# A change to a kernel

A Trainium2 kernel in Tile. Each change is traced through the code before it is run; then its result is given, and at the end why.

## The inputs

From the reference program:

~~~python
kernel_name = 'mk_adj_resnorm_d2_adj_512_c753b2'
def setup_inputs(seed: int = 0):
    np.random.seed(seed)
    _w = jnp.asarray
    def _rec_inputs():
        import jax
        import jax.numpy as jnp
        _gk = jax.random.key(seed)
        x = 7.22e-05 + 1 * jax.random.normal(jax.random.fold_in(_gk, 1), (128, 128, 512), jnp.float32)
        _w = (1.0 + jnp.arange(128, dtype=jnp.float32)) ** -0.5
        _w = _w / _w.mean()
        _pij = jnp.clip(0.03125 * _w[:, None] * _w[None, :], 0.0, 1.0)
        _a = jax.random.uniform(jax.random.fold_in(_gk, 2), (128, 128, 128)) < _pij
        adj = _a.astype(jnp.int32)
        return x, adj
    x, adj = _rec_inputs()
    def _L0_gnn_setup():
        import jax, jax.numpy as jnp
        import numpy as np
        EMBED_DIM = 512
        N_HEADS = 8
        HEAD_DIM = EMBED_DIM // N_HEADS
        NEG_INF = -1000000000.0
        key = jax.random.key(seed)
        ks = jax.random.split(key, 10)
        bs, n_agents = (64, 256)
        inputs = jax.random.normal(ks[0], (bs, n_agents, EMBED_DIM), dtype=jnp.float32)
        adj = jax.random.randint(ks[1], (bs, n_agents, n_agents), 0, 2, dtype=jnp.int32)
        s = 1.0 / np.sqrt(EMBED_DIM)
        Wq = jax.random.normal(ks[2], (EMBED_DIM, EMBED_DIM), dtype=jnp.float32) * s
        Wk = jax.random.normal(ks[3], (EMBED_DIM, EMBED_DIM), dtype=jnp.float32) * s
        Wv = jax.random.normal(ks[4], (EMBED_DIM, EMBED_DIM), dtype=jnp.float32) * s
        Wo = jax.random.normal(ks[5], (EMBED_DIM, EMBED_DIM), dtype=jnp.float32) * s
        bq = jnp.zeros((EMBED_DIM,), jnp.float32)
        bk = jnp.zeros((EMBED_DIM,), jnp.float32)
        bv = jnp.zeros((EMBED_DIM,), jnp.float32)
        bo = jnp.zeros((EMBED_DIM,), jnp.float32)
        return {'inputs': inputs, 'adj': adj, 'Wq': Wq, 'bq': bq, 'Wk': Wk, 'bk': bk, 'Wv': Wv, 'bv': bv, 'Wo': Wo, 'bo': bo}
    _L0_gnn_all = _L0_gnn_setup()
    _L0_gnn_in = {k: v for k, v in _L0_gnn_all.items() if k in ('Wq', 'bq', 'Wk', 'bk', 'Wv', 'bv', 'Wo', 'bo', )}
    del _L0_gnn_all
    def _L1_gnn_setup():
        import jax, jax.numpy as jnp
        import numpy as np
        ALPHA = 0.2
        def _leaky(x):
            return jnp.where(x >= 0, x, ALPHA * x)
        key = jax.random.key(seed)
        k1, k2, k3, k4 = jax.random.split(key, 4)
        B, N, F_in, F_out = (4, 2048, 512, 512)
        h = jax.random.normal(k1, (B, N, F_in), dtype=jnp.float32)
        W = jax.random.normal(k2, (F_in, F_out), dtype=jnp.float32) * 0.05
        a = jax.random.normal(k3, (2 * F_out, 1), dtype=jnp.float32) * 0.05
        adj = jax.random.randint(k4, (B, N, N), 0, 2, dtype=jnp.int32)
        return {'h': h, 'W': W, 'a': a, 'adj': adj}
    _L1_gnn_all = _L1_gnn_setup()
    _L1_gnn_in = {k: v for k, v in _L1_gnn_all.items() if k in ('W', 'a', )}
    del _L1_gnn_all
    return {
        "x": x,
        "adj": adj,
        "L0_gnn_Wq": _L0_gnn_in["Wq"],
        "L0_gnn_bq": _L0_gnn_in["bq"],
        "L0_gnn_Wk": _L0_gnn_in["Wk"],
        "L0_gnn_bk": _L0_gnn_in["bk"],
        "L0_gnn_Wv": _L0_gnn_in["Wv"],
        "L0_gnn_bv": _L0_gnn_in["bv"],
        "L0_gnn_Wo": _L0_gnn_in["Wo"],
        "L0_gnn_bo": _L0_gnn_in["bo"],
        "L1_gnn_W": _L1_gnn_in["W"],
        "L1_gnn_a": _L1_gnn_in["a"],
    }
~~~

## The kernel

This version passes the check below.

~~~python
from contextlib import ExitStack
import concourse.bass as bass
import concourse.tile as tile
from concourse import mybir
from concourse.masks import make_identity
from concourse._compat import with_exitstack
F32 = mybir.dt.float32
BF16 = mybir.dt.bfloat16
I32 = mybir.dt.int32
AF = mybir.ActivationFunctionType
ALU = mybir.AluOpType
AX = mybir.AxisListType
PSUM = bass.MemoryType.PSUM
H = 8
GROUP = 4
EPS = 1e-5
ALPHA = 0.2
BIG = -1e30
@with_exitstack
def kernel_body(
    ctx: ExitStack,
    tc: tile.TileContext,
    x: bass.AP,
    adj: bass.AP,
    Wq: bass.AP,
    bq: bass.AP,
    Wk: bass.AP,
    bk: bass.AP,
    Wv: bass.AP,
    bv: bass.AP,
    Wo: bass.AP,
    bo: bass.AP,
    W1: bass.AP,
    a1: bass.AP,
    out: bass.AP,
):
    nc = tc.nc
    B, P, D = x.shape
    assert P == 128 and B % GROUP == 0 and D == 4 * P
    NC = D // P
    HD = D // H
    HALF = D // 2
    QSCALE = 1.0 / float(HD) ** 0.5
    const = ctx.enter_context(tc.tile_pool(name="const", bufs=1))
    big = ctx.enter_context(tc.tile_pool(name="big", bufs=2))
    work = ctx.enter_context(tc.tile_pool(name="work", bufs=1))
    small = ctx.enter_context(tc.tile_pool(name="small", bufs=3))
    dram = ctx.enter_context(tc.tile_pool(name="dram", bufs=3, space=bass.MemoryType.DRAM))
    ps_mm = ctx.enter_context(tc.tile_pool(name="ps_mm", bufs=5, space=PSUM))
    ps_st = ctx.enter_context(tc.tile_pool(name="ps_st", bufs=1, space=PSUM))
    def psum(name):
        return ps_mm.tile([P, D], F32, name=name, tag="mm")
    ident = const.tile([P, P], F32, name="ident")
    make_identity(nc, ident)
    mhalf = const.tile([P, 1], F32, name="mhalf")
    nc.gpsimd.memset(mhalf, -0.5)
    b_rows = small.tile([2 * NC, P], F32, name="b_rows", tag="e", bufs=1)
    b_cols = const.tile([P, 2, NC], F32, name="b_cols")
    def turn_biases():
        p_b = psum("p_b")
        nc.tensor.transpose(p_b[:, : 2 * NC], b_rows, ident[: 2 * NC, : 2 * NC])
        nc.vector.tensor_scalar_mul(b_cols[:, 0, :], p_b[:, :NC], QSCALE)
        nc.vector.tensor_copy(b_cols[:, 1, :], p_b[:, NC : 2 * NC])
    def load_blocks(w, columns, queue, spread_rows=True, only=None):
        for o, t in enumerate(columns):
            if only not in (None, o):
                continue
            if spread_rows:
                rows = w.rearrange("(q k c i) (o f) -> o q i k c f", q=4, k=2, c=2, o=2)
                for q in range(4):
                    queue.dma_start(t[32 * q : 32 * q + 32, :, :, :HALF], rows[o, q])
            else:
                rows = w.rearrange("(k c p) (o f) -> o k p c f", k=2, c=2, o=2)
                for k in range(2):
                    queue.dma_start(t[:, k, :, :HALF], rows[o, k])
    PLACE = (0, 1, 3, 6, 2, 5, 4)
    def right_blocks(t):
        return [
            lambda: nc.vector.tensor_sub(t[2], t[2], t[0]),
            lambda: nc.vector.tensor_sub(t[5], t[3], t[2]),
            lambda: nc.vector.tensor_sub(t[4], t[5], t[0]),
            lambda: nc.vector.tensor_sub(t[6], t[1], t[5]),
        ]
    def places(w):
        return [w[:, n] for n in range(7)]
    def columns(w):
        return w[:, 0:2], w[:, 2:4]
    wq = const.tile([P, 7, 2, HALF], F32, name="wq")
    wk = const.tile([P, 7, 2, HALF], F32, name="wk")
    wo = const.tile([P, 7, 2, HALF], F32, name="wo")
    w1 = const.tile([P, 7, 2, HALF + 1], F32, name="w1")
    wv = dram.tile([7, P, 2, HALF], F32, name="wv", bufs=1)
    bo_b = const.tile([P, D], F32, name="bo_b")
    def load_wv():
        tiles = [big.tile([P, 2, 2, HALF], F32, name="wv_t", tag="v", bufs=3) for _ in range(3)]
        tiles.append(work.tile([P, 2, 2, HALF], F32, name="wv_t", tag="paT"))
        t = [tiles[n // 2][:, n % 2] for n in range(7)]
        load_blocks(Wv, tiles[:2], nc.sync)
        def write(n):
            return lambda: nc.sync.dma_start(wv[n], t[PLACE[n]])
        ops = right_blocks(t)
        return [write(0)] + ops + [write(n) for n in (4, 5, 1, 6, 3, 2)]
    def load_bias():
        nc.sync.dma_start(bo_b, bo.partition_broadcast(P))
        return [lambda: nc.vector.tensor_sub(bo_b[:, HALF:], bo_b[:, HALF:], bo_b[:, :HALF])]
    def load_w1():
        load_blocks(W1, columns(w1), nc.sync)
        a_b = work.tile([P, 2, D], F32, name="a_b", tag="x1T")
        nc.sync.dma_start(
            a_b.rearrange("p s f -> p (s f)"),
            a1.rearrange("f o -> (f o)").partition_broadcast(P),
        )
        sums = small.tile([P, 2, 2, 2, 2], F32, name="wa", bufs=1)
        def dots(k, o, c):
            def run():
                for s in range(2):
                    scr = work.tile([P, HALF], F32, name="wa_scr", tag="x1S")
                    nc.vector.scalar_tensor_tensor(
                        scr,
                        w1[:, 2 * o + k, c, :HALF],
                        1.0,
                        a_b[:, s, o * HALF : (o + 1) * HALF],
                        op0=ALU.mult,
                        op1=ALU.mult,
                        accum_out=sums[:, s, k, o, c : c + 1],
                    )
            return run
        def last_column(k, o):
            def run():
                for c in range(2):
                    nc.vector.tensor_add(
                        w1[:, 2 * o + k, c, HALF:],
                        sums[:, o, k, 0, c : c + 1],
                        sums[:, o, k, 1, c : c + 1],
                    )
            return run
        every = [(k, o) for k in range(2) for o in range(2)]
        ops = [dots(k, o, c) for k, o in every for c in range(2)]
        return ops + [last_column(k, o) for k, o in every] + right_blocks(places(w1))
    X, XT, XS, Q, K, V, MF, OT, X1T, X1, WH = ({} for _ in range(11))
    def spread(src):
        z = work.tile([P, 4, P], F32, name="xz", bufs=3)
        block = src.rearrange("(a i) (q e) -> q i a e", i=32, q=4)
        for q in range(4):
            nc.sync.dma_start(z[32 * q : 32 * q + 32], block[q])
        return z
    def transpose_blocks(dst, z):
        nc.vector.transpose(
            dst.rearrange("p c (a i) -> p a c i", i=32),
            z.rearrange("p a (c i) -> p a c i", i=32),
        )
    def load_x(b):
        X[b] = spread(x[b])
    def load_residual(b):
        X1[b] = work.tile([P, D], F32, name="x1", bufs=7)
        nc.sync.dma_start(X1[b], x[b])
    def transpose_x(b):
        g, j = divmod(b, GROUP)
        if j == 0:
            XT[g] = big.tile([P, NC, GROUP * P], F32, name="xT")
        transpose_blocks(XT[g][:, :, j * P : (j + 1) * P], X.pop(b))
    def sum_x(g):
        sums = big.tile([P, 3, 2, 2 * P], F32, name="xS")
        XS[g], ops = left_blocks(XT[g], sums)
        return lambda: [op() for op in ops]
    def left_blocks(xT, sums):
        xt = xT.rearrange("p (i c) (h t) -> p i h c t", i=2, h=2)
        a11, a12, a21, a22 = (xt[:, i, h] for h in range(2) for i in range(2))
        ops = [
            lambda: nc.gpsimd.tensor_add(sums[:, 0], a21, a22),
            lambda: nc.gpsimd.tensor_sub(sums[:, 1], sums[:, 0], a11),
            lambda: nc.gpsimd.tensor_sub(sums[:, 2], a11, a21),
            lambda: nc.gpsimd.tensor_sub(a21, a12, sums[:, 1]),
        ]
        return (a11, a12, a21, a22, sums[:, 0], sums[:, 1], sums[:, 2]), ops
    ORDER = (
        ("p1", "t0"),
        ("p5",),
        ("p6", "t2"),
        ("p2", "c11"),
        ("p7", "t3", "c22"),
        ("p4", "c21"),
        ("p3", "c12"),
    )
    def strassen(bank, multiply, read, add):
        p, t = {}, {}
        def product(role, n, start=False):
            def run():
                if start:
                    p[role] = bank(role)
                multiply(p[role], n, start)
            return run
        def copy(name, o):
            def run():
                t[name] = read(name, p["y"], o)
            return run
        def block(h, o, role, name=None):
            return lambda: add(h, o, p[role], t.get(name))
        return {
            "p1": product("y", 0, True),
            "t0": copy("t0", 0),
            "p5": product("w", 4, True),
            "p6": product("y", 5),
            "t2": copy("t2", 1),
            "p2": product("x", 1, True),
            "c11": block(0, 0, "x", "t0"),
            "p7": product("y", 6),
            "t3": copy("t3", 1),
            "c22": block(1, 1, "w", "t3"),
            "p4": product("y", 3),
            "c21": block(1, 0, "y"),
            "p3": product("w", 2),
            "c12": block(0, 1, "w", "t2"),
        }
    def in_order(pieces):
        def step(names):
            return lambda: [pieces[name]() for name in names]
        return [step(names) for names in ORDER]
    def copy_out(dst, p, o, bias):
        if bias is None:
            nc.scalar.copy(dst, p)
            return
        for m in range(2):
            col = bias[:, 2 * o + m : 2 * o + m + 1]
            nc.scalar.activation(dst[:, m, :], p[:, m, :], AF.Identity, bias=col)
    def group_product(g, turn, weight, out, transposed_out, bias=None):
        def bank(role):
            tag = "abc"[("ywx".index(role) - turn) % 3]
            return ps_st.tile([P, 2, 2 * P], F32, name=f"st_{role}", tag=tag)
        def multiply(p, n, start):
            w, xs = weight(n), XS[g][n]
            for m in range(2):
                cols = slice(m * P, (m + 1) * P)
                for kc in range(2):
                    lhs, rhs = xs[:, kc, cols], w[:, kc, :]
                    if transposed_out:
                        lhs, rhs = w[:, kc, cols], xs[:, kc, :]
                    nc.tensor.matmul(
                        p[:, m, :],
                        lhs,
                        rhs,
                        start=start and m == 0 and kc == 0,
                        stop=True,
                        skip_group_check=True,
                    )
        def read(name, p, o):
            t = work.tile([P, 2, 2 * P], F32, name=f"st_{name}")
            copy_out(t, p, o, bias)
            return t
        def add(h, o, p, t):
            if t is None:
                copy_out(out(h, o), p, o, bias)
            else:
                nc.vector.tensor_add(out(h, o), p, t)
        return strassen(bank, multiply, read, add)
    def products(g):
        for h in range(2):
            Q[g, h] = big.tile([P, NC, HALF], F32, name="qT", bufs=4)
            K[g, h] = big.tile([P, NC, HALF], F32, name="kT", bufs=3)
            V[g, h] = big.tile([P, 2, D], F32, name="v", bufs=3)
        def features_first(dst):
            return lambda h, o: dst[g, h][:, 2 * o : 2 * o + 2, :]
        def tokens_first(dst):
            return lambda h, o: dst[g, h][:, :, o * HALF : (o + 1) * HALF]
        ring, todo = {}, [0, 4, 5, 1, 6, 3, 2]
        def fetch():
            if todo:
                n = todo.pop(0)
                ring[n] = work.tile([P, 2, HALF], F32, name="wv_n", bufs=3)
                nc.sync.dma_start(ring[n], wv[n])
        pieces = [
            group_product(g, 3 * g, lambda n: wq[:, PLACE[n]], features_first(Q), True, b_cols[:, 0, :]),
            group_product(g, 3 * g + 1, lambda n: wk[:, PLACE[n]], features_first(K), True),
            group_product(g, 3 * g + 2, ring.pop, tokens_first(V), False),
        ]
        chains = [in_order(chain) for chain in pieces]
        def with_fetch(step, n=1):
            def run():
                step()
                for _ in range(n):
                    fetch()
            return run
        chains[1][0] = with_fetch(chains[1][0], 2)
        chains[2][0] = with_fetch(chains[2][0])
        chains[1][5] = with_fetch(chains[1][5])
        for n in (1, 2, 3):
            chains[2][n] = with_fetch(chains[2][n])
        order = [chains[0][n] for n in ((0, 3, 1, 2, 4) if g == 0 else range(5))]
        if g == 0:
            first = order[0]
            order[0] = lambda: (first(), other_half())
        order += [chains[1][0], *chains[0][5:], *chains[1][1:5]]
        order += [chains[2][0], chains[1][6], chains[1][5], *chains[2][1:5]]
        return order + chains[2][5:], pieces[2], fetch
    def pair_product(xs, w, add, bias=None, home=None, bank=None):
        width = w.shape[-1]
        def multiply(p, n, start):
            start = start and (bias is None or n == 1)
            for kc in range(2):
                nc.tensor.matmul(
                    p[:, :width],
                    xs()[n][:, kc, :],
                    w[:, PLACE[n], kc, :],
                    start=start and kc == 0,
                    stop=True,
                    skip_group_check=True,
                )
        def read_out(name, p, o):
            t = home(name) if home else work.tile([P, HALF + 1], F32, name=f"pr_{name}")
            nc.scalar.copy(t[:, :width], p[:, :width])
            return t[:, :width]
        ready = {}
        def biased(role, half):
            def run():
                ready[role] = psum(f"p_{role}")
                nc.scalar.copy(ready[role][:, :HALF], bias[:, half * HALF : (half + 1) * HALF])
            return run
        def get_bank(role):
            if role in ready:
                return ready.pop(role)
            return bank(role) if bank else psum(f"p_{role}")
        pieces = strassen(
            get_bank,
            multiply,
            read_out,
            lambda h, o, p, t: add(h, o, p[:, :width], t),
        )
        if bias is not None:
            pieces["by"], pieces["bw"] = biased("y", 0), biased("w", 1)
        return pieces
    def load_mask(b):
        MF[b] = small.tile([P, P], I32, name="adj", bufs=2)
        nc.sync.dma_start(MF[b], adj[b])
    def mask_float(b):
        a = MF[b]
        MF[b] = small.tile([P, P], BF16, name="mf", bufs=9)
        nc.scalar.copy(MF[b], a)
    def mask(b):
        nc.vector.tensor_scalar(MF[b], MF[b], 0.0, BIG, ALU.is_le, ALU.mult)
    class Softmax:
        def __init__(self, b, homes=None):
            self.b = b
            self.homes = homes
        def tile(self, name, shape):
            home = self.homes and self.homes.get(name)
            return home(shape) if home else work.tile(shape, F32, name=name)
        def scores(self):
            b = self.b
            q, k = (a[b // GROUP, b % GROUP // 2] for a in (Q, K))
            cols = slice(b % 2 * P, (b % 2 + 1) * P)
            self.lg = [psum(f"lg{r}").rearrange("p (c k) -> p c k", c=NC) for r in range(2)]
            for c in range(NC):
                for r in range(2):
                    rows = slice(r * HD, (r + 1) * HD)
                    nc.tensor.matmul(
                        self.lg[r][:, c, :],
                        q[rows, c, cols],
                        k[rows, c, cols],
                        start=c == 0,
                        stop=True,
                        skip_group_check=True,
                    )
        def add(self, r):
            if r == 0:
                self.pa = self.tile("pa", [P, 4, H, 32])
            by_head = self.pa.rearrange("p b h k -> p h b k")
            mf = MF[self.b].rearrange("p (b k) -> p b k", b=4)
            nc.vector.tensor_add(
                by_head[:, r * NC : (r + 1) * NC],
                self.lg[r].rearrange("p c (b k) -> p c b k", b=4),
                mf.unsqueeze(1).to_broadcast([P, NC, 4, 32]),
            )
        def reduce(self):
            by_head = self.pa.rearrange("p b h k -> p h b k")
            self.nmax = small.tile([P, H], F32, name="nmax", bufs=4)
            nc.vector.tensor_reduce(self.nmax, by_head, AX.XY, ALU.max, negate=True)
            self.sums = small.tile([P, H], F32, name="sums", bufs=4)
            self.rs = small.tile([P, H], F32, name="rs", bufs=4)
        def maxima(self):
            self.add(0)
            self.add(1)
            self.reduce()
        def exp(self, *heads):
            for h in heads:
                nc.scalar.activation(
                    self.pa[:, :, h, :],
                    self.pa[:, :, h, :],
                    AF.Exp,
                    bias=self.nmax[:, h : h + 1],
                    accum_out=self.sums[:, h : h + 1],
                )
        def reciprocals(self, half):
            heads = slice(half * NC, (half + 1) * NC)
            nc.vector.reciprocal(self.rs[:, heads], self.sums[:, heads])
        def divide(self, *heads):
            for h in heads:
                nc.scalar.activation(
                    self.pa[:, :, h, :], self.pa[:, :, h, :], AF.Copy, scale=self.rs[:, h : h + 1]
                )
        def store(self):
            self.d = dram.tile([P, 4, H * 32], F32, name="pa_dram")
            nc.sync.dma_start(self.d, self.pa.rearrange("p b h k -> p b (h k)"))
        def fetch(self):
            self.paz = self.tile("paz", [P, 4, H * 32])
            block = self.d.rearrange("(a i) b e -> b i a e", i=32)
            for k in range(4):
                nc.sync.dma_start(self.paz[32 * k : 32 * k + 32], block[k])
        def spread(self):
            self.store()
            self.fetch()
        def transpose(self):
            self.paT = self.tile("paT", [P, H, P])
            nc.vector.transpose(
                self.paT.rearrange("p h (a i) -> p a h i", i=32),
                self.paz.rearrange("p a (h k) -> p a h k", k=32),
            )
        def attend(self):
            b = self.b
            v = V[b // GROUP, b % GROUP // 2][:, b % 2, :]
            self.oT = psum("p_oT").rearrange("p (c q) -> p c q", c=NC)
            for c in range(NC):
                for r in range(2):
                    h = 2 * c + r
                    nc.tensor.matmul(
                        self.oT[r * HD : (r + 1) * HD, c, :],
                        v[:, h * HD : (h + 1) * HD],
                        self.paT[:, r * NC + c, :],
                        start=c == 0,
                        stop=True,
                        skip_group_check=True,
                    )
        def copy(self):
            pair, h = divmod(self.b, 2)
            if h == 0:
                OT[pair] = self.tile("oT", [P, NC, 2 * P])
            for c in range(NC):
                nc.scalar.activation(
                    OT[pair][:, c, h * P : (h + 1) * P],
                    self.oT[:, c, :],
                    AF.Identity,
                    bias=b_cols[:, 1, c : c + 1],
                )
        def sum(self, *which):
            for n in which:
                pair_blocks(OT, self.b // 2, "oS")[1][n]()
    sum_homes = {}
    def pair_blocks(T, pair, name):
        if not isinstance(T[pair], tuple):
            home = sum_homes.get((name, pair))
            shape = [P, 3, 2, P]
            T[pair] = left_blocks(T[pair], home(shape) if home else work.tile(shape, F32, name=name))
        return T[pair]
    class Norm:
        def __init__(self, src, on_scalar=False):
            self.src, self.on_scalar = src, on_scalar
        def stats(self):
            st = small.tile([P, 6], F32, name="st", bufs=4)
            nc.vector.bn_stats(st, self.src)
            self.mv = small.tile([P, 2], F32, name="mv", bufs=4)
            nc.vector.bn_aggr(self.mv, st)
        def rstd(self):
            ve = small.tile([P, 1], F32, name="ve", bufs=4)
            nc.gpsimd.tensor_scalar_add(ve, self.mv[:, 1:2], EPS)
            self.r = small.tile([P, 1], F32, name="rstd", bufs=4)
            nc.gpsimd.tensor_tensor(self.r, ve, mhalf, ALU.pow)
            if self.on_scalar:
                minus = small.tile([P, 1], F32, name="minus", bufs=4)
                nc.gpsimd.tensor_scalar_mul(minus, self.mv[:, 0:1], -1.0)
                self.shift = small.tile([P, 1], F32, name="shift", bufs=4)
                nc.gpsimd.tensor_tensor(self.shift, minus, self.r, ALU.mult)
        def apply(self):
            if self.on_scalar:
                nc.scalar.activation(
                    self.src, self.src, AF.Identity, bias=self.shift, scale=self.r
                )
                return
            nc.vector.tensor_scalar(
                self.src, self.src, self.mv[:, 0:1], self.r, ALU.subtract, ALU.mult
            )
    class LayerZero:
        def __init__(self, pair, homes=None, on_scalar=False):
            self.pair = pair
            self.on_scalar = on_scalar
            self.homes = homes or {}
            self.y = self.norms = None
            self.d = {}
            pieces = pair_product(lambda: pair_blocks(OT, pair, "oS")[0], wo, self.add, bo_b)
            for name, piece in pieces.items():
                setattr(self, name, piece)
        def residual(self, h, src, o=None):
            dst = X1[2 * self.pair + h]
            if o is not None:
                dst = dst[:, o * HALF : (o + 1) * HALF]
            nc.vector.scalar_tensor_tensor(dst, src, 0.0, dst, op0=ALU.max, op1=ALU.add)
        def add(self, h, o, p, t):
            if h == 0:
                if o == 0:
                    home = self.homes.get("y")
                    self.y = home([P, D]) if home else work.tile([P, D], F32, name="y")
                nc.vector.tensor_add(self.y[:, o * HALF : (o + 1) * HALF], p, t)
                if o == 1:
                    self.residual(0, self.y)
            elif o == 1:
                nc.vector.tensor_add(t, p, t)
                self.residual(1, t, 1)
            else:
                self.residual(1, p, 0)
        def stats(self, h):
            self.norms = self.norms or [
                Norm(X1[2 * self.pair + n], self.on_scalar) for n in range(2)
            ]
            self.norms[h].stats()
        def rstd(self, h):
            self.norms[h].rstd()
        def apply(self, h):
            self.norms[h].apply()
        def store(self, h):
            self.d[h] = dram.tile([P, D], F32, name="x1_dram", bufs=4)
            nc.sync.dma_start(self.d[h], X1[2 * self.pair + h])
        def fetch(self, h):
            X[2 * self.pair + h, 1] = spread(self.d[h])
        def transpose(self, h):
            if self.pair not in X1T:
                home = self.homes.get("x1T")
                X1T[self.pair] = (
                    home([P, NC, 2 * P]) if home else work.tile([P, NC, 2 * P], F32, name="x1T")
                )
            dst = X1T[self.pair][:, :, h * P : (h + 1) * P]
            transpose_blocks(dst, X.pop((2 * self.pair + h, 1)))
        def sum(self, *which):
            for n in which:
                pair_blocks(X1T, self.pair, "x1S")[1][n]()
        def steps(self):
            steps = in_order(vars(self))
            p4, p3 = steps[5:]
            def with_norm_1():
                p4()
                self.stats(1)
                self.rstd(1)
            def with_norm_0():
                p3()
                self.stats(0)
                self.rstd(0)
                self.apply(1)
                self.store(1)
                later.append(self)
            return steps[:5] + [with_norm_1, with_norm_0]
        def go_back(self):
            self.apply(0)
            self.store(0)
            self.fetch(1)
            self.fetch(0)
    class LayerOne:
        def __init__(self, pair, home=None, bank=None):
            def add(h, o, p, t):
                b = 2 * pair + h
                if b not in WH:
                    WH[b] = work.tile([P, 2, HALF + 1], F32, name="wh", bufs=4)
                dst = WH[b][:, o, :]
                if t is None:
                    nc.scalar.copy(dst, p)
                else:
                    nc.vector.tensor_add(dst, p, t)
            pieces = pair_product(lambda: pair_blocks(X1T, pair, "x1S")[0], w1, add, home=home, bank=bank)
            for name, piece in pieces.items():
                setattr(self, name, piece)
        def steps(self):
            return in_order(vars(self))
    class Edge:
        def __init__(self, b, homes=None, on_scalar=False):
            self.b = b
            self.homes = homes or {}
            self.on_scalar = on_scalar
        def tile(self, name, shape, pool, bufs):
            home = self.homes.get(name)
            return home(shape) if home else pool.tile(shape, F32, name=name, bufs=bufs)
        def sender(self):
            self.s = WH[self.b][:, :, HALF : HALF + 1]
            self.e = self.tile("e", [P, P], small, 1)
            nc.scalar.activation(self.e, MF.pop(self.b), AF.Identity, bias=self.s[:, 0, :])
        def turn(self):
            self.p = psum("p_e")[:, :P]
            nc.tensor.transpose(self.p, self.e, ident)
        def add(self):
            nc.scalar.activation(self.e, self.p, AF.Identity, bias=self.s[:, 1, :])
        def maxima(self):
            e = self.e
            self.att = self.tile("att", [P, P], small, 2)
            nc.vector.scalar_tensor_tensor(self.att, e, ALPHA, e, op0=ALU.mult, op1=ALU.max)
            self.nmax = small.tile([P, 1], F32, name="nmax1", bufs=4)
            nc.vector.tensor_reduce(self.nmax, self.att, AX.X, ALU.max, negate=True)
        def exp(self):
            self.total = small.tile([P, 1], F32, name="total", bufs=4)
            nc.scalar.activation(self.att, self.att, AF.Exp, bias=self.nmax, accum_out=self.total)
        def divide(self):
            rt = small.tile([P, 1], F32, name="rt", bufs=4)
            nc.vector.reciprocal(rt, self.total)
            nc.vector.tensor_scalar(self.att, self.att, rt, None, ALU.mult)
        def product(self):
            self.ph = psum("p_h")
            wh = WH.pop(self.b)[:, :, :HALF]
            nc.tensor.matmul(
                self.ph.rearrange("p (o f) -> p o f", o=2), self.att, wh, start=True, stop=True
            )
        def copy(self):
            self.z = self.tile("z", [P, D], work, 1)
            nc.scalar.copy(self.z, self.ph)
        def residual(self):
            z = self.z
            nc.vector.scalar_tensor_tensor(z, z, ALPHA, z, op0=ALU.mult, op1=ALU.max)
            nc.vector.tensor_add(z, z, X1.pop(self.b))
        def stats(self):
            self.norm = Norm(self.z, self.on_scalar)
            self.norm.stats()
        def rstd(self):
            self.norm.rstd()
        def apply(self):
            self.norm.apply()
        def store(self):
            nc.sync.dma_start(out[self.b], self.z)
    def on(b):
        return 0 <= b < B
    engines = {
        mybir.EngineType.PE,
        mybir.EngineType.DVE,
        mybir.EngineType.Activation,
        mybir.EngineType.SP,
        mybir.EngineType.Pool,
    }
    ctx.enter_context(tc.manual_schedule(engines=engines))
    class Nothing:
        def __getattr__(self, name):
            return lambda *args: None
    none = Nothing()
    group_steps = []
    later = []
    sums = []
    def x1_sums():
        while sums:
            sums.pop().sum(0, 1, 2, 3)
    zero = {}
    chores = []
    sm = fin = edge = coming = none
    def x_turns(t):
        if t < 0:
            return {-3: (), -2: (4,), -1: (5, 6, 7)}[t]
        return [b for b in [(), (t + 7, t + 8), (t + 8,), (t + 8,)][t % GROUP] if on(b)]
    x_rows = [work.tile([P, 2, D], F32, name="x_rows", tag=tag) for tag in ("pa", "paz")]
    for b in range(2):
        nc.sync.dma_start(x_rows[0][:, b, :], x[b])
    nc.sync.dma_start(b_rows[:NC, :], bq.rearrange("(c p) -> c p", p=P))
    nc.sync.dma_start(b_rows[NC:, :], bv.rearrange("(c p) -> c p", p=P))
    load_blocks(Wq, columns(wq), nc.scalar, only=0)
    for b in range(2):
        nc.scalar.dma_start(x_rows[1][:, b, :], x[2 + b])
    load_blocks(Wq, columns(wq), nc.sync, only=1)
    load_blocks(Wk, columns(wk), nc.sync)
    XT[0] = big.tile([P, NC, GROUP * P], F32, name="xT")
    def order_features(b):
        rows = x_rows[b // 2][:, b % 2, :]
        turned = work.tile([P, D], F32, name="x_turned", tag="xz", bufs=3)
        nc.vector.tensor_copy(
            turned.rearrange("p (c q i) -> p c q i", q=4, c=4),
            rows.rearrange("p (q c i) -> p c q i", q=4, c=4),
        )
        return turned
    def transpose_rows(b, turned, copy):
        p = psum("p_x").rearrange("p (c k) -> p c k", c=NC)
        for c in range(NC):
            nc.tensor.transpose(p[:, c, :], turned[:, c * P : (c + 1) * P], ident)
        copy(XT[0][:, :, b * P : (b + 1) * P], p)
    def scale(n):
        nc.vector.tensor_scalar_mul(wq[:, n], wq[:, n], QSCALE)
    wq_sums = right_blocks(places(wq))
    turned = [order_features(b) for b in range(2)]
    transpose_rows(0, turned[0], nc.vector.tensor_copy)
    transpose_rows(1, turned[1], nc.scalar.copy)
    turn_biases()
    scale(0)
    scale(1)
    add_x = sum_x(0)
    def other_half():
        for b in (2, 3):
            transpose_rows(b, order_features(b), nc.scalar.copy)
        scale(2)
        wq_sums[0]()
        add_x()
        scale(3)
        for op in wq_sums[1:]:
            op()
    chores += right_blocks(places(wk)) + load_wv()
    END = B - GROUP
    for t in range(-3, END):
        pair_steps = []
        if t % GROUP == 1 and on(t + 3):
            group_steps, v_pieces, fetch_v = products((t + 3) // GROUP)
        if t % 2 == 1 and on(t - 3):
            pair_steps = zero[(t - 3) // 2] = LayerZero((t - 3) // 2)
            pair_steps = pair_steps.steps()
        if t % 2 == 0 and on(t - 6):
            pair_steps = LayerOne((t - 6) // 2).steps()
        def group(n=1):
            for _ in range(min(n, len(group_steps))):
                group_steps.pop(0)()
            for _ in range(min(3 * n if t == -3 else n, len(chores))):
                chores.pop(0)()
        def pair(n=1):
            for _ in range(min(n, len(pair_steps))):
                pair_steps.pop(0)()
        if on(t + 1):
            load_mask(t + 1)
        if t == -1:
            load_blocks(Wo, columns(wo), nc.sync, spread_rows=False)
            late_chores = right_blocks(places(wo)) + load_bias()
        if t == 1:
            late_chores = load_w1()
        if t in (0, 2):
            chores += late_chores
        last, sm = sm, Softmax(t) if on(t) else none
        sm.scores()
        if t % 2 == 1 and on(t - 3):
            zero[(t - 3) // 2].by()
            zero[(t - 3) // 2].bw()
        while later:
            later.pop(0).go_back()
        if t < 3:
            sm.maxima()
            group(2)
            if on(t - 2):
                load_residual(t - 2)
            if t == 0 and on(GROUP):
                sum_x(1)()
            sm.exp(0, 1, 2, 3)
            last.transpose()
            group()
            sm.reciprocals(0)
            sm.exp(4, 5, 6, 7)
            sm.reciprocals(1)
            sm.divide(0, 1, 2)
            group()
            last.attend()
            sm.divide(3, 4)
            last.copy()
            if t % 2 == 0 and t > 0:
                last.sum(0, 1, 2, 3)
            sm.divide(5, 6, 7)
            if on(t + 1):
                mask_float(t + 1)
        else:
            sm.maxima()
            group()
            edge = coming
            edge.turn()
            edge.add()
            fin.residual()
            if on(t - 2):
                load_residual(t - 2)
            edge.maxima()
            fin.stats()
            fin.rstd()
            x1_sums()
            if t % GROUP == 0 and on(t + GROUP):
                sum_x(t // GROUP + 1)()
            pair()
            sm.exp(0, 1, 2, 3)
            edge.exp()
            pair()
            sm.exp(4, 5)
            last.transpose()
            group()
            sm.reciprocals(0)
            pair()
            sm.exp(6)
            fin.apply()
            fin.store()
            sm.exp(7)
            edge.divide()
            pair()
            sm.reciprocals(1)
            sm.divide(0, 1, 2, 3)
            group()
            sm.divide(4, 5)
            pair()
            sm.divide(6, 7)
            if on(t + 1):
                mask_float(t + 1)
            group()
        sm.spread()
        for b in x_turns(t):
            transpose_x(b)
        for b in x_turns(t + 1):
            load_x(b)
        if on(t + 1):
            mask(t + 1)
        pair(2)
        if t % 2 == 0 and on(t - 4):
            layer = zero.pop((t - 4) // 2)
            layer.transpose(0)
            layer.transpose(1)
            sums.append(layer)
        group(21 if t % GROUP == 0 else 1)
        coming = Edge(t - 6) if on(t - 6) and t + 1 < END else none
        coming.sender()
        fin = edge
        fin.product()
        fin.copy()
        if t >= 3:
            last.attend()
            last.copy()
            if t % 2 == 0:
                last.sum(0, 1, 2, 3)
        if t == END - 1 or t < 3:
            x1_sums()
    def block(w, n, count=1):
        def home(shape):
            flat = w[:, n : n + count].rearrange("p n c f -> p (n c f)")
            size = 1
            for length in shape[1:]:
                size *= length
            flat = flat[:, :size]
            if len(shape) == 2:
                return flat
            names = "abc"[: len(shape) - 1]
            sizes = dict(zip(names[1:], shape[2:]))
            return flat.rearrange(f"p ({' '.join(names)}) -> p {' '.join(names)}", **sizes)
        return home
    def part(w, n, k):
        return lambda shape: w[:, n].rearrange("p c f -> p (c f)")[:, k * P : (k + 1) * P]
    def spare(tag, bufs):
        return lambda shape: big.tile(shape, F32, name="spare", tag=tag, bufs=bufs)
    def sum_home(name):
        return work.tile([P, HALF + 1], F32, name=f"pr_{name}", tag=f"st_{name}")
    def wk_home(name):
        return block(wk, ("t0", "t2", "t3").index(name))([P, HALF + 1])
    def end_bank(role):
        return ps_st.tile([P, D], F32, name=f"p_{role}", tag="abc"["ywx".index(role)])
    class Load:
        def __init__(self, b):
            self.b = b
        def x(self):
            load_residual(self.b)
        def adj(self):
            load_mask(self.b)
        def cast(self):
            mask_float(self.b)
        def mask(self):
            mask(self.b)
    class Pieces:
        def __init__(self, pieces):
            for name, piece in pieces.items():
                setattr(self, name, piece)
    homes = [
        {"oT": spare("kT", 3)},
        {"pa": spare("xT", 2), "paz": spare("xS", 2), "paT": spare("qT", 4)},
        {},
        {"pa": spare("xT", 2), "paz": spare("xS", 2), "paT": spare("qT", 4)},
    ]
    fin.on_scalar = True
    jobs = {"sl": sm, "el": fin, "v": Pieces(v_pieces)}
    jobs["v"].fetch = fetch_v
    for n in range(4):
        jobs[f"s{n}"] = Softmax(END + n, homes[n])
    jobs["al"] = later.pop()
    for n in range(3):
        extra = {"x1T": block(wq, 0, 2), "y": block(wk, 4)} if n == 1 else {}
        jobs[f"a{n}"] = LayerZero(END // 2 - 1 + n, extra, on_scalar=True)
    jobs["al"].homes = {"x1T": block(wq, 0, 2)}
    sum_homes["oS", END // 2] = spare("kT", 3)
    for pair in (END // 2 - 2, END // 2):
        sum_homes["x1S", pair] = block(wq, 2, 2)
    for n in range(5):
        home = sum_home if n % 2 else wk_home
        jobs[f"b{n}"] = LayerOne(
            END // 2 - 3 + n, home=home, bank=end_bank if n else None
        )
    z_homes = [None, block(wq, 4), block(wq, 5), block(wq, 6)]
    for n in range(11):
        jobs[f"e{n}"] = Edge(
            END - 7 + n,
            {"z": z_homes[n % 4], "e": part(wk, 6, n % 4), "att": part(wk, 5, n % 4)},
            on_scalar=True,
        )
    for n in range(6):
        jobs[f"x{n}"] = jobs[f"m{n - 2}"] = Load(END - 2 + n)
    PLAN = """
        v.p5 x0.x el.residual m1.adj s0.scores m2.adj v.fetch al.apply.0 x1.x b0.p1
        sl.transpose al.fetch.1 v.p6 b0.t0 s0.add.0 m1.cast s0.add.1 m3.adj al.store.0
        s1.scores s0.reduce v.t2 v.fetch v.p2 m1.mask s0.exp.4.5 s1.add.0 s1.add.1 s0.exp.6.7
        al.fetch.0 s1.reduce b0.p6 s0.exp.0.1 b0.p5 s0.exp.2.3 v.c11 v.fetch s1.exp.4.5 v.p7
        s0.reciprocals.1 s0.reciprocals.0 el.stats s0.divide.2.3 al.transpose.1 s0.divide.4.5
        el.rstd b0.p2 b0.t2 al.transpose.0 s0.divide.0.1 b0.p7 al.sum.0 b0.c11 s0.divide.6.7
        b1.p1 al.sum.1 s1.exp.6.7 s0.store al.sum.2 b0.t3 s1.reciprocals.1 s1.exp.0.1 b0.p4
        b0.c22 al.sum.3 s1.divide.4.5 b0.p3 b0.c21 s0.fetch s1.divide.6.7 s2.scores b0.c12 v.t3
        e0.sender e0.turn s1.exp.2.3 v.c22 v.p4 m2.cast s1.reciprocals.0 e0.add m2.mask s2.add.0
        s1.divide.2.3 v.p3 s2.add.1 s1.divide.0.1 b1.t0 s2.reduce s1.store v.c21 b1.p6 el.apply
        v.c12 s2.exp.2.3 el.store s3.scores e0.maxima s2.exp.6.7 s1.fetch sl.attend e0.exp
        s2.exp.4.5 e0.divide e1.sender e1.turn b1.p5 s0.transpose sl.copy e0.product m3.cast
        s2.reciprocals.1 sl.sum.0 e1.add m3.mask b1.p2 s3.add.0 s2.divide.6.7 sl.sum.1
        s1.transpose s2.divide.4.5 a0.by a0.p1 sl.sum.2 b1.t2 e0.copy sl.sum.3 b1.p7 b1.c11 a0.t0
        s3.add.1 s2.exp.0.1 a0.p6 s3.reduce b1.t3 s0.attend a0.t2 e0.residual s3.exp.0.1 a0.p7
        s3.exp.6.7 a0.bw a0.p5 b1.c22 x2.x a0.t3 s2.reciprocals.0 e1.maxima s3.exp.2.3 a0.p4
        s2.divide.0.1 a0.c22 b1.p3 e1.exp s3.reciprocals.0 s2.divide.2.3 a0.c21 a0.p3 e1.divide
        s3.divide.0.1 s2.store a0.stats.1 e1.product s3.divide.2.3 b1.c12 a0.rstd.1 s3.exp.4.5
        s1.attend e0.stats e1.copy e3.sender e3.turn s3.reciprocals.1 e0.rstd b1.p4 s0.copy e1.residual
        s2.fetch s1.copy a0.p2 e1.stats x3.x s3.divide.6.7 a0.c11 s1.sum.0 a0.c12 s3.divide.4.5
        s1.sum.1 e3.add s3.store a0.stats.0 s1.sum.2 e0.apply a1.by a1.p1 b1.c21 e1.rstd e0.store
        e3.maxima a0.apply.1 e2.sender e2.turn a1.p2 a1.t0 a0.store.1 s2.transpose e3.exp a0.rstd.0 a1.p6
        e2.add s3.fetch e1.apply e2.maxima a1.bw a1.p5 s1.sum.3 a1.t2 a0.apply.0 e3.divide a1.p7
        e1.store e2.exp a1.c11 a0.fetch.1 s2.attend e2.divide a1.t3 a1.c22 a1.p4 s2.copy
        a0.store.0 s3.transpose a1.p3 a1.c21 a1.stats.1 s3.attend a0.transpose.1 a0.fetch.0
        a1.rstd.1 e3.product s3.copy a1.c12 e2.product e3.copy a1.stats.0 s3.sum.0 a2.p2
        a1.apply.1 s3.sum.1 e3.residual e2.copy a1.store.1 a2.bw a2.p5 s3.sum.2 a0.transpose.0 a2.by a2.p1
        a1.rstd.0 x5.x e2.residual b2.p1 a2.t0 a0.sum.0 a1.apply.0 a1.fetch.1 a2.p6 a2.c11
        s3.sum.3 b2.t0 e2.stats b2.p5 a0.sum.1 a2.t2 e3.stats x4.x a0.sum.2 a2.p7 a1.store.0
        a0.sum.3 b2.p6 a2.t3 e2.rstd a2.c22 a2.p4 b2.t2 a1.transpose.1 a2.p3 e3.rstd e2.apply
        a1.fetch.0 a2.c21 b2.p7 a2.stats.1 e3.apply e4.sender e4.turn a2.c12 a2.rstd.1 b2.p2 e2.store
        b2.t3 e3.store e4.add b2.p4 a2.stats.0 a2.apply.1 b2.c22 a2.rstd.0 b2.c21 a2.store.1
        b2.c11 b2.p3 a1.transpose.0 e6.sender e6.turn e4.maxima a2.apply.0 a1.sum.0 b3.p1 e6.add
        a2.store.0 a1.sum.1 b2.c12 b3.p2 e4.exp e6.maxima b3.t0 a2.fetch.1 a1.sum.2 e5.sender e5.turn
        b3.p6 e4.divide a1.sum.3 e5.add e6.exp e5.maxima e4.product b3.t2 a2.fetch.0 e6.divide
        e5.exp b3.p7 b3.c11 e4.copy e5.divide e6.product b3.t3 e4.residual b3.p5 e6.copy
        e4.stats e5.product a2.transpose.0 e4.rstd b3.p4 e5.copy a2.transpose.1 b4.p2 b3.c22
        b3.c21 a2.sum.0 e4.apply e6.residual b4.p1 a2.sum.1 e4.store b3.p3 a2.sum.2 b4.t0
        e6.stats a2.sum.3 b4.p6 b3.c12 e6.rstd b4.c11 b4.p5 b4.t2 e5.residual b4.p7 e6.apply
        e5.stats e8.sender e8.turn e6.store e7.sender e7.turn b4.t3 e8.add b4.p4 b4.c22 e5.rstd e7.add e8.maxima
        b4.p3 b4.c21 e7.maxima e8.exp e10.sender e10.turn e5.apply b4.c12 e7.exp e5.store e8.divide
        e9.sender e9.turn e10.add e7.divide e8.product e9.add e10.maxima e7.product e8.copy e9.maxima
        e10.exp e7.copy e8.residual e9.exp e8.stats e10.divide e8.rstd e9.divide e10.product
        e7.residual e9.product e8.apply e10.copy e8.store e7.stats e9.copy e10.residual e7.rstd
        e10.stats e7.apply e9.residual e7.store e10.rstd e9.stats e10.apply e10.store e9.rstd
        e9.apply e9.store
    """
    for piece in PLAN.split():
        name, method, *numbers = piece.split(".")
        getattr(jobs[name], method)(*map(int, numbers))
_INS = [
    "x",
    "adj",
    "L0_gnn_Wq",
    "L0_gnn_bq",
    "L0_gnn_Wk",
    "L0_gnn_bk",
    "L0_gnn_Wv",
    "L0_gnn_bv",
    "L0_gnn_Wo",
    "L0_gnn_bo",
    "L1_gnn_W",
    "L1_gnn_a",
]
def kernel(**inputs):
    import numpy as _np
    import concourse.bacc as _bacc
    from concourse.bass_utils import run_bass_kernel_spmd as _run
    nc = _bacc.Bacc("TRN2", target_bir_lowering=False, num_devices=1)
    arrays, args = {}, []
    for name in _INS:
        a = _np.ascontiguousarray(inputs[name])
        arrays[f"in_{name}_dram"] = a
        args.append(
            nc.dram_tensor(
                f"in_{name}_dram", a.shape, mybir.dt.from_np(a.dtype), kind="ExternalInput"
            ).ap()
        )
    shape = tuple(inputs["x"].shape)
    args.append(nc.dram_tensor("out_0_dram", shape, F32, kind="ExternalOutput").ap())
    with tile.TileContext(nc) as tc:
        kernel_body(tc, *args)
    r = _run(nc, [arrays], core_ids=[0])
    return r.results[0]["out_0_dram"]
~~~

## The check

Each version is built for the chip and then run in the instruction-level simulator with its race detector on. The run must end, and the outputs must be finite and agree with the reference within bounds. A version can fail by a data race, a semaphore race, a deadlock, NaN or inf, wrong values, a read of memory that it has not written, or a refusal by the build. The simulator fills memory that was never written with NaN and refuses most reads of bytes that still belong to an earlier tile. Tile gives a tile its slot at its first write; tiles of one tag take their slots in the order in which the code first writes them, while other ready work may be reordered; a deadlock over slots is found when the kernel is built.

## Change 1, to the kernel above

~~~diff
--- before.py
+++ after.py
@@ -105,11 +105,10 @@
         return [lambda: nc.vector.tensor_sub(bo_b[:, HALF:], bo_b[:, HALF:], bo_b[:, :HALF])]
     def load_w1():
         load_blocks(W1, columns(w1), nc.sync)
-        a_b = work.tile([P, 2, D], F32, name="a_b", tag="x1T")
-        nc.sync.dma_start(
-            a_b.rearrange("p s f -> p (s f)"),
-            a1.rearrange("f o -> (f o)").partition_broadcast(P),
-        )
+        a_b = [work.tile([P, D], F32, name="a_b", tag="wh", bufs=4) for _ in range(2)]
+        for s in range(2):
+            half = a1[s * D : (s + 1) * D].rearrange("f o -> (f o)")
+            nc.sync.dma_start(a_b[s], half.partition_broadcast(P))
         sums = small.tile([P, 2, 2, 2, 2], F32, name="wa", bufs=1)
         def dots(k, o, c):
             def run():
@@ -119,7 +118,7 @@
                         scr,
                         w1[:, 2 * o + k, c, :HALF],
                         1.0,
-                        a_b[:, s, o * HALF : (o + 1) * HALF],
+                        a_b[s][:, o * HALF : (o + 1) * HALF],
                         op0=ALU.mult,
                         op1=ALU.mult,
                         accum_out=sums[:, s, k, o, c : c + 1],
@@ -690,10 +689,13 @@
             op()
     chores += right_blocks(places(wk)) + load_wv()
     END = B - GROUP
+    first_homes = {"pa": lambda shape: work.tile(shape, F32, name="pa", tag="x1T")}
     for t in range(-3, END):
         pair_steps = []
         if t % GROUP == 1 and on(t + 3):
+            rest = group_steps
             group_steps, v_pieces, fetch_v = products((t + 3) // GROUP)
+            group_steps = rest + group_steps
         if t % 2 == 1 and on(t - 3):
             pair_steps = zero[(t - 3) // 2] = LayerZero((t - 3) // 2)
             pair_steps = pair_steps.steps()
@@ -702,28 +704,35 @@
         def group(n=1):
             for _ in range(min(n, len(group_steps))):
                 group_steps.pop(0)()
-            for _ in range(min(3 * n if t == -3 else n, len(chores))):
+            for _ in range(min((3 if t == -3 else 2 if t >= 3 else 1) * n, len(chores))):
                 chores.pop(0)()
         def pair(n=1):
             for _ in range(min(n, len(pair_steps))):
                 pair_steps.pop(0)()
         if on(t + 1):
             load_mask(t + 1)
-        if t == -1:
+        if t == 0:
             load_blocks(Wo, columns(wo), nc.sync, spread_rows=False)
             late_chores = right_blocks(places(wo)) + load_bias()
-        if t == 1:
+        if t == 2:
             late_chores = load_w1()
-        if t in (0, 2):
+        if t in (1, 3):
             chores += late_chores
-        last, sm = sm, Softmax(t) if on(t) else none
+        last, sm = sm, Softmax(t, first_homes if t in (1, 3) else None) if on(t) else none
         sm.scores()
         if t % 2 == 1 and on(t - 3):
             zero[(t - 3) // 2].by()
             zero[(t - 3) // 2].bw()
+        if t == 4:
+            sm.maxima()
+            group()
+        if t == 5:
+            group(2)
         while later:
             later.pop(0).go_back()
         if t < 3:
+            if t == 1:
+                group(2)
             sm.maxima()
             group(2)
             if on(t - 2):
@@ -738,17 +747,14 @@
             sm.reciprocals(1)
             sm.divide(0, 1, 2)
             group()
-            last.attend()
             sm.divide(3, 4)
-            last.copy()
-            if t % 2 == 0 and t > 0:
-                last.sum(0, 1, 2, 3)
             sm.divide(5, 6, 7)
             if on(t + 1):
                 mask_float(t + 1)
         else:
-            sm.maxima()
-            group()
+            if t != 4:
+                sm.maxima()
+                group()
             edge = coming
             edge.turn()
             edge.add()
@@ -762,7 +768,10 @@
             if t % GROUP == 0 and on(t + GROUP):
                 sum_x(t // GROUP + 1)()
             pair()
-            sm.exp(0, 1, 2, 3)
+            sm.exp(0, 1)
+            if t == 4:
+                group()
+            sm.exp(2, 3)
             edge.exp()
             pair()
             sm.exp(4, 5)
@@ -793,24 +802,24 @@
         if on(t + 1):
             mask(t + 1)
         pair(2)
-        if t % 2 == 0 and on(t - 4):
+        if t == 5 or t % 2 == 0 and on(t - 6):
             layer = zero.pop((t - 4) // 2)
             layer.transpose(0)
             layer.transpose(1)
             sums.append(layer)
-        group(21 if t % GROUP == 0 else 1)
+            if t == 5:
+                x1_sums()
+        if t not in (0, 4):
+            group(21 if t % GROUP == 0 else 1)
         coming = Edge(t - 6) if on(t - 6) and t + 1 < END else none
         coming.sender()
         fin = edge
         fin.product()
         fin.copy()
-        if t >= 3:
-            last.attend()
-            last.copy()
-            if t % 2 == 0:
-                last.sum(0, 1, 2, 3)
-        if t == END - 1 or t < 3:
-            x1_sums()
+        last.attend()
+        last.copy()
+        if t % 2 == 0:
+            last.sum(0, 1, 2, 3)
     def block(w, n, count=1):
         def home(shape):
             flat = w[:, n : n + count].rearrange("p n c f -> p (n c f)")
~~~

### Trace

1. The diff in order.
   - `load_w1`: `a_b` becomes two [P, D] tiles on work tag `wh` (bufs=4) instead of one on `x1T`.
   - `dots` reads `a_b[s]`.
   - `first_homes` puts `pa` of softmaxes 1 and 3 on tag `x1T`.
   - `rest + group_steps` carries unfinished group steps across `products`.
   - Chore rate is 2 per step from t=3.
   - Wo loads at t=0 and its chores join at t=1; W1 loads at t=2 and its chores join at t=3.
   - At t=4 `sm.maxima` and a group step come before `go_back`; extra group steps run at t=1, 4 and 5.
   - The first layer's transposes (tag `xz`, bufs=3) move from t=4 to t=5, with `x1_sums` after them.
   - The flush `group(21)` is dropped at t=0 and t=4.
   - `attend`, `copy` and `sum` for t<3 move to the end of the trip.

2. Group step count. `products` returns 5+1+2+4+1+1+1+4+2 = 21 steps. Trips -3, -2 and -1 run 5 each, so 15 are done. Those include all of Q and K, so `scores(0)` has its operands. Trip 0 runs 4 (19 done), leaving 2, which are p4/c21 and p3/c12 of V. Trip 1 runs those two in its extra `group(2)`, then 5 of group 1. V[0,0] is therefore complete before `last.attend()` at the end of trip 1. Trips 2 and 3 bring group 1 to 15. Trip 4 runs one early, one between the exps and three later: 20. One is left. Trip 5 starts with `group(2)`: that leftover, then `chains[0][0]` of group 2. V[1,0] is complete before `attend` of batch 4.

3. Do late steps read a reused XT or XS slot? XT[2] is first written by `transpose_x(8)` in trip 1, after the two leftovers. XT[3] is first written in trip 5, after that trip's leftover. XS[2] is written in trip 4, when group 0 is finished. The reads precede the new writers, so this closes.

4. Weights. Wo has 4+1 chores; trip 1 makes 2+2+1+1+1 = 7 chances, so `wo` and `bo_b` are ready for trip 3. W1 has 8+4+4 = 16 chores; trip 3 runs 10 and trip 4 the other 6. LayerOne(0) begins at trip 6. The `a_b` tiles take 512 floats per partition within a `wh` slot of 514, and the first WH tile comes at trip 6. `a1[s * D : (s + 1) * D]` selects exactly the 512 values that the old `a_b[:, s]` held.

5. Tag `x1T`: `pa` is 4·8·32 = 1024 floats, the same as NC·2P. The `pa` of trips 1 and 3 is released by its store. The first real X1T write is in trip 5. `wa_scr` on `x1S` ends in trip 4, before the sums of trip 5. No cycle appears there.

6. Tag `xz`: three slots, used by `spread`. At trip 3, `x_turns(4)` is empty, so nothing is loaded, and X[11] has been transposed. The slots are all free. Layer 0 enters `later` at the end of trip 3's seven pair steps. In trip 4 `go_back` issues `self.fetch(1)` and `self.fetch(0)`: two slots held. At the end of trip 4, `for b in x_turns(t + 1): load_x(b)` has `x_turns(5)` = (12, 13). `load_x(12)` takes the third slot and `load_x(13)` needs a fourth.

7. Who frees a slot for it? Before the change, `layer.transpose(0)` ran on Vector a few lines later in trip 4, with no SP work needed in between. Now the condition `t == 5 or t % 2 == 0 and on(t - 6)` is false at t=4, since on(-2) is false. The layer transposes stand in trip 5, after `transpose_x(12)` and `transpose_x(13)`. The earliest release of any `xz` slot is thus `transpose_x(12)` on Vector, behind trip 5's body.

8. Can Vector reach `transpose_x(12)` while SP waits in `load_x(13)`? `manual_schedule(engines=engines)` lists SP, Activation, DVE, PE and Pool, so each stream keeps the written order. After `load_x(13)` SP has trip 5's `load_mask(6)`, i.e. `nc.sync.dma_start(MF[b], adj[b])`. In trip 5 `mask_float(6)` reads that tile with `nc.scalar.copy(MF[b], a)`. Activation therefore stops there, because adj[6] is never fetched.

9. Does Vector need anything from Activation after that copy and before `transpose_x(12)`? Up to `transpose_x(12)`, trip 5's group calls take: leftover and `chains[0][0]`; then [1] after maxima, [2] after `last.transpose()`, [3] after the first divides, and [4] just after `mask_float`. ORDER[4] is ("p7", "t3", "c22"). `t3` goes through `copy_out` with the Q bias, an `nc.scalar.activation` queued behind `mask_float(6)`. `c22` is `nc.vector.tensor_add(out(h, o), p, t)`, reads that t3, and is written before `transpose_x(12)`.

10. The cycle: Vector c22 waits for Activation t3; t3 stands behind mask_float(6); that waits for adj[6]; its DMA stands behind load_x(13) on SP; that waits for an `xz` slot; the slot waits for transpose_x(12), behind c22. Could another slot open? The two fetched layer tiles are read only by `layer.transpose`, later still. The two `adj` buffers do not help, since the load itself is what is queued. Is the queue order real? The Trainium skill's architecture page says each engine has its own instruction stream with its own program counter, synchronised only by semaphores, and `manual_schedule(engines=engines)` keeps SP's stream in written order, so SP's later load cannot pass the blocked one.

11. PSUM tag `mm`, five banks: at trip 5 `scores` takes 2, `by` and `bw` take 2 more, and `maxima` frees the first pair before `p2` takes one. In trips 1 and 2 the moved `attend` takes one bank when no scores are live. No second cycle is found there.

12. Weighing: the carry-over of group steps and the retagged tiles close. The `xz` demand of four against three, with its only release behind work that needs the blocked queue, holds on every ordered schedule and arises before any run. The forecast is a slot deadlock found at build time. The residual doubt is whether the builder may move work despite the manual schedule.

Verdict before the run: it deadlocks (chance of passing: 6 in 100).

### Result

The version deadlocked.

~~~text
DeadlockException: Deadlock detected!
Tile xz_977 (needed by I-978, InstDMACopy from kernel.py::144) is waiting for a slot of tag 'xz' (without tag= or offset=, a tile's tag is its name) of pool 'work' (bufs=3); all of that tag's slots are held by xz_894, xz_899, xz_972.
If the tiles on a line above must be live at the same time, raise bufs= for their tag or give some of them another tag.
  line 975, in kernel: with tile.TileContext(nc) as tc:
~~~

## Trying a fix

Steps 6 to 10 already found this fault. The message's xz_894 and xz_899 are most likely the two tiles of `go_back`, xz_972 that of `load_x(12)`, and the waiting xz_977 with I-978 that of `load_x(13)`, against `bufs=3`.

~~~diff
--- before.py
+++ after.py
@@ -797,7 +797,10 @@
         sm.spread()
         for b in x_turns(t):
+            if b not in X:
+                load_x(b)
             transpose_x(b)
         for b in x_turns(t + 1):
-            load_x(b)
+            if (t, b) != (4, 13):
+                load_x(b)
         if on(t + 1):
             mask(t + 1)
~~~

Trip 4 now asks for three `xz` slots. In trip 5 batch 13 takes the slot that `transpose_x(12)` frees, and batch 14 the one that `transpose_x(13)` frees, so SP waits only on earlier Vector work. Layer 0 frees its two before trip 6's `go_back`. XT[3] stays complete long before `sum_x(3)`. Slot counts of K, V, XT and PSUM were recounted and close; a second fault hidden by the first is the remaining risk. Chance of passing: 83 in 100.

The patched version passed the check.

The run confirms that the split loads fit three `xz` slots, though the patched version was not run on a chip. The patch cures the fault. It gives up only trip 4's early load of batch 13, which now starts after `transpose_x(12)`. The forecast's "complete long before `sum_x(3)`" is too strong: `transpose_x(15)` stands near the end of trip 7, and `sum_x(3)` stands in trip 8. The run did not test the other hunks of change 1 alone.

## Why change 1 failed

The rule that decides is in the code: `manual_schedule(engines=engines)` keeps each stream in written order, so a load that lacks a slot holds back each later DMA on SP.

The changed condition `t == 5 or t % 2 == 0 and on(t - 6)` is false at t=4. Vector then meets a block earlier than the one in step 10. LayerZero(1)'s fifth pair step in trip 5 has a `c22` too, which runs `self.residual(1, t, 1)` on X1[3]. The DMA of `load_residual(3)` stands on SP behind `load_x(13)`, and that pair step comes before `transpose_x(12)`. The loop over `mask_float(6)` is a second one through the same blocked load.

In the first kernel the same four tiles were wanted, but `layer.transpose(0)` followed in trip 4, where `pair(2)` is empty and `mask(5)` needs only earlier loads.

On a chip. The build stops while the instructions are being ordered, so no program exists and nothing reaches a chip.

The trace in hindsight. The forecast of a slot deadlock at build time was right. Steps 6 and 7 decided it, with the count of four against three and the postponed release. One step is false. Step 5 says "`wa_scr` on `x1S` ends in trip 4"; the 8 `dots` come first among the 16 chores and trip 3 runs 10, so it ends in trip 3.

The cycle in steps 8 to 10 is real but not the first block: the residual on X1[3], at pair step 5, stands before the group's `c22`, and the trace omits it. With the load of batch 13 moved behind `transpose_x(12)`, the patched version opens both loops.

The failing run settles step 12's doubt whether the builder would move work out of the cycle: it did not.

To carry over. When a change postpones the consumer of tiles in a small tag under a manual schedule, count the tiles of that tag that are live at once before it runs. If they outnumber the slots, check whether work ahead of the first release waits, directly or through another engine, on anything queued behind the instruction that lacks a slot.
